# A change to a kernel

A Trainium2 kernel in raw Bass. Each change is traced through the code before it is run; then its result is given, and at the end why.

## The inputs

From the reference program:

~~~python
kernel_name = 'mk_macaron_d1_jaxref_r4_98a085'
_drawn_inputs = setup_inputs
def setup_inputs(seed: int=0):
    np.random.seed(seed)
    _w = jnp.asarray
    def _L0_attn_setup():
        import jax, jax.numpy as jnp
        import numpy as np
        B, T = (4, 512)
        D_MODEL = 256
        N_HEADS = 8
        HEAD_DIM = 64
        KV_LRANK = 64
        def _orthogonalize_per_head(w):
            chunks = w.reshape(N_HEADS, HEAD_DIM, D_MODEL)
            def ns(m):
                A = m @ m.T
                Bm = 1.5 * jnp.eye(HEAD_DIM, dtype=m.dtype) - 0.5 * A
                return Bm @ m
            return jax.vmap(ns)(chunks).reshape(w.shape)
        key = jax.random.key(seed)
        ks = jax.random.split(key, 6)
        def lin(k, out_dim, in_dim):
            bound = 1.0 / np.sqrt(in_dim)
            return jax.random.uniform(k, (out_dim, in_dim), jnp.float32, -bound, bound)
        Wq = _orthogonalize_per_head(lin(ks[0], N_HEADS * HEAD_DIM, D_MODEL))
        return {'x': jax.random.normal(ks[1], (B, T, D_MODEL), jnp.float32), 'Wq': Wq, 'Wkv_down': lin(ks[2], KV_LRANK, D_MODEL), 'Wk_up': lin(ks[3], N_HEADS * HEAD_DIM, KV_LRANK), 'Wv_up': lin(ks[4], N_HEADS * HEAD_DIM, KV_LRANK), 'Wo': lin(ks[5], D_MODEL, N_HEADS * HEAD_DIM)}
    _L0_attn_in = _L0_attn_setup()
    def _L0_ffn_setup():
        import jax, jax.numpy as jnp
        import numpy as np
        B, S, H, I, E = (2, 1024, 256, 128, 8)
        key = jax.random.key(seed)
        ks = jax.random.split(key, 5)
        scale_h = 1.0 / np.sqrt(H)
        scale_i = 1.0 / np.sqrt(I)
        return {'hidden_states': jax.random.normal(ks[0], (B, S, H), dtype=jnp.float32), 'gate_w': jax.random.normal(ks[1], (E, H), dtype=jnp.float32) * scale_h, 'w_gate': jax.random.normal(ks[2], (E, I, H), dtype=jnp.float32) * scale_h, 'w_up': jax.random.normal(ks[3], (E, I, H), dtype=jnp.float32) * scale_h, 'w_down': jax.random.normal(ks[4], (E, H, I), dtype=jnp.float32) * scale_i}
    _L0_ffn_in = _L0_ffn_setup()
    _d = {'L0_attn_x': _L0_attn_in['x'], 'L0_attn_Wq': _L0_attn_in['Wq'], 'L0_attn_Wkv_down': _L0_attn_in['Wkv_down'], 'L0_attn_Wk_up': _L0_attn_in['Wk_up'], 'L0_attn_Wv_up': _L0_attn_in['Wv_up'], 'L0_attn_Wo': _L0_attn_in['Wo'], 'L0_ffn_gate_w': _L0_ffn_in['gate_w'], 'L0_ffn_w_gate': _L0_ffn_in['w_gate'], 'L0_ffn_w_up': _L0_ffn_in['w_up'], 'L0_ffn_w_down': _L0_ffn_in['w_down']}
    _x0 = _d['L0_attn_x']
    _d['L0_attn_x'] = jax.random.normal(jax.random.fold_in(jax.random.key(seed), 1), (4, 1024, 256), dtype=_x0.dtype)
    del _x0
    return _d
def setup_inputs(seed=0):
    import zlib
    import numpy as np
    out = dict(_drawn_inputs(seed))
    spreads = {}
    factors = {'L0_attn_Wq': 3.989,
     'L0_attn_Wkv_down': 4.05,
     'L0_attn_Wk_up': 3.821,
     'L0_attn_Wv_up': 3.5,
     'L0_attn_Wo': 3.448}
    for name, (base, spread) in spreads.items():
        noise = np.random.default_rng([zlib.crc32(name.encode()), seed]).standard_normal(out[name].shape)
        drawn = base * np.exp(spread * noise) if base else spread * noise
        out[name] = jnp.asarray(drawn.astype(out[name].dtype))
    for name, factor in factors.items():
        out[name] = (out[name] * factor).astype(out[name].dtype)
    return out
~~~

## The kernel

This version passes the check below. Parts that the changes do not touch are left out, as marked.

~~~python
from contextlib import ExitStack
import concourse.bass as bass
from concourse import mybir
from concourse.alu_op_type import AluOpType as ALU
ACT = mybir.ActivationFunctionType
F32 = mybir.dt.float32
F32R = mybir.dt.float32r
I32 = mybir.dt.int32
AX_X = mybir.AxisListType.X
ds = bass.ds
P = 128
D = 256
DC = D // P
BATCH = 4
SEQ = 1024
TOK = BATCH * SEQ
NT = TOK // P
HEADS = 8
HD = 64
PAIRS = HEADS // 2
EXPERTS = 8
INNER = 128
SLOT_TILES = NT + EXPERTS
SLOTS = SLOT_TILES * P
EPS = 1e-5
SCALE = HD ** -0.5
HALF = 512
QT = SEQ // P
KT = SEQ // P
STEPS = 2 * KT
MAXES = 2 * QT * 2
LOADS = 4
RING = 4
A_STEPS = (5, 7)
def build(nc, x_in, gate_t, w_gu, w_dn, w_q, w_k, w_v, w_o_t, w_kvd, out):
    with ExitStack() as ctx:
        def sb(name, shape, dt=F32):
            return ctx.enter_context(nc.sbuf_tensor(name, shape, dt))
        sems = {}
        def sem(name):
            if name not in sems:
                sems[name] = ctx.enter_context(nc.semaphore(name))
            return sems[name]
        sorted_x = nc.dram_tensor("sorted_x", [SLOTS, D], F32, kind="Internal").ap()
        sorted_y = nc.dram_tensor("sorted_y", [SLOTS, D], F32, kind="Internal").ap()
# ... lines 46 to 56 left out
        ident = sb("ident", [P, P])
        before = sb("before", [P, P])
        ones = sb("ones", [P, P])
# ... lines 60 to 70 left out
        top_q = sb("top_q", [P, 2 * QT])
        shift_q = sb("shift_q", [P, 4 * QT])
        shift_t = sb("shift_t", [4 * QT, P], F32R)
        denom = sb("denom", [P, 2, 4])
        inv_denom = sb("inv_denom", [P, 2, 4])
        xn_t = arena_a[:, :].rearrange("p (c n) -> p c n", c=DC)
        gu_sb = arena_a[:, 0:4096].rearrange("p (e c n) -> p e c n", e=EXPERTS, c=DC)
        dn_sb = arena_a[:, 4096:6144].rearrange("p (e n) -> p e n", e=EXPERTS)
        def route_tmp(n):
            return arena_a[:, 6144 + n * 256:6144 + (n + 1) * 256].rearrange("p (t e) -> p t e", e=EXPERTS)
        att_o = arena_b[:, 0:4096].rearrange("p (h n) -> p h n", h=PAIRS)
        prob = arena_b[:, 4096:6144].rearrange("p (b a n) -> p b a n", b=2, a=2)
        prob_sum = arena_b[:, 6144:8192].rearrange("p (b a n) -> p b a n", b=2, a=2)
        take_at = [0]
        def take(n, w):
            a = take_at[0]
            take_at[0] += n * w
            return arena_b[:, a:a + n * w].rearrange("p (b n) -> p b n", b=n)
# ... lines 89 to 101 left out
        ps = [ctx.enter_context(nc.psum_tensor(f"ps{i}", [P, 2, HALF], F32)) for i in range(3)]
        ps_o = ctx.enter_context(nc.psum_tensor("ps_o", [P, HALF], F32))
        ps_x = ctx.enter_context(nc.psum_tensor("ps_x", [P, HALF], F32))
# ... lines 105 to 109 left out
        def x_tile(t):
            return x_res[:, ds(t * D, D)] if not isinstance(t, int) else x_res[:, t * D:(t + 1) * D]
        def each(eng, n, body):
            body(0, True)
            with eng.Fori(1, n) as i:
                body(i, False)
        block = ctx.enter_context(nc.Block())
        def pe_transposed(pe, tag, logits):
            def logit(i, k):
                n = 2 * i + k
                pe.wait_ge(sem(f"col_ready_{tag}"), n + 1)
                for j in range(2):
                    for c in range(DC):
                        last = nc.tensor.matmul(banks[2][:, ds((2 * n + j) * EXPERTS, EXPERTS)],
                                                x_col[:, k, j * D + c * P:j * D + (c + 1) * P], gate_w[:, c, :],
                                                start=(c == 0), stop=(c == DC - 1))
                last.then_inc(sem(f"logit_{tag}"), 1)
            def body(i, first):
                for k in range(2):
# ... lines 129 to 172 left out
        def link(ins):
            link_count[0] += 1
            ins.then_inc(sem("dve_link"), 1)
            nc.vector.wait_ge(sem("dve_link"), link_count[0])
        def tile_stats(t, tag):
            nc.vector.bn_stats(stats[:, ds(t, 1), :], x_tile(t)).then_inc(sem(f"stats_{tag}"), 1)
# ... lines 179 to 199 left out
        def act_std(act, tag):
            act.wait_ge(sem(f"var_{tag}"), 1)
            nc.scalar.activation(st[:, 3, :], st[:, 1, :], ACT.Sqrt).then_inc(sem(f"std_{tag}"), 1)
# ... lines 203 to 261 left out
        def pool_row0(pool, tag):
            row0 = arena_a[:, 6144 + 1400:6144 + 1400 + SLOT_TILES]
            pool.iota(row0, [[P, SLOT_TILES]], base=0, channel_multiplier=0,
                      allow_small_or_imprecise_dtypes=True).then_inc(sem(f"row0_{tag}"), 1)
        def pe_ranks(pe, tag):
            pe.wait_ge(sem(f"one_hot_{tag}"), 1)
            hot = route_tmp(0).rearrange("p t e -> p (t e)")
            nc.tensor.matmul(banks[3][:, 0:NT * EXPERTS], before[:, :], hot, start=True, stop=True) \
                .then_inc(sem(f"ranks_{tag}"), 1)
            nc.tensor.matmul(banks[4][:, 0:NT * EXPERTS], ones[:, :], hot, start=True, stop=True) \
                .then_inc(sem(f"ranks_{tag}"), 1)
        def act_exp_top(act, tag):
            act.wait_ge(sem(f"top_{tag}"), 1)
            nc.scalar.activation(st[:, 3, :], st[:, 7, :], ACT.Exp, scale=-1.0).then_inc(sem(f"exp_top_{tag}"), 1)
# ... lines 276 to 286 left out
        def pool_scatter(pool, tag):
            pool.wait_ge(sem("zero_filled"), 16)
            for t in range(NT):
                k = t % RING
                pool.wait_ge(sem(f"to_scatter_{tag}"), 2 * (t + 1))
                pool.indirect_dma_start(sorted_x[:, :], bass.IndirectOffsetOnAxis(ap=slot_now[:, k:k + 1], axis=0),
                                        rows_out[:, k, :], None).then_inc(sem(f"scattered{k}_{tag}"), 16)
# ... lines 294 to 296 left out
            def load(i, first):
                for k in range(RING):
                    t = RING * i + k
                    row = t * P if first else sp.snap(t * P)
                    if not first:
                        sp.wait_ge(sem(f"in_turned_{tag}"), t - RING + 1)
                    sp.dma_start(rows_in[:, k, :], sorted_x[ds(row, P), :]).then_inc(sem(f"in{k}_{tag}"), 16)
# ... lines 304 to 306 left out
        def old(t, n):
            return not isinstance(t, int) or t >= n
        def in_range(t):
            return not isinstance(t, int) or 0 <= t < SLOT_TILES
        def expert_tiles(eng, tile):
            groups = SLOT_TILES // RING
            for t in range(2 * RING):
                tile(t, t % RING)
            with eng.Fori(2, groups - 1) as i:
                for k in range(RING):
                    tile(RING * i + k, k)
            for t in range(SLOT_TILES - RING, SLOT_TILES + 3):
                tile(t, t % RING)
        def pe_experts(pe, tag):
            def turn(t, k):
                pe.wait_ge(sem(f"in{k}_{tag}"), 16 * (t // RING + 1) if isinstance(t, int) else (t - k) * 4 + 16)
                if old(t, 2):
                    pe.wait_ge(sem(f"in_copied_{tag}"), t - 1)
                for c in range(DC):
                    last = nc.tensor.transpose(banks[k % 2][:, c * P:(c + 1) * P], rows_in[:, k, c * P:(c + 1) * P],
                                               ident[:, :])
                last.then_inc(sem(f"in_turned_{tag}"), 1)
            def expert(t):
                return pe.value_load(tile_expert[0:1, ds(t, 1)], min_val=0, max_val=EXPERTS - 1)
# ... lines 331 to 340 left out
            def turn_hidden(t, k):
                pe.wait_ge(sem(f"hid_{tag}"), t + 1)
                if old(t, 2):
                    pe.wait_ge(sem(f"hid_copied_{tag}"), t - 1)
                nc.tensor.transpose(banks[4 + k % 2][:, 0:P], hid[:, k % 2, :], ident[:, :]) \
                    .then_inc(sem(f"hid_turned_{tag}"), 1)
            def down(t, k):
                e = expert(t)
                pe.wait_ge(sem(f"hid_copied_{tag}"), t + 1)
                if old(t, 2):
                    pe.wait_ge(sem(f"y_ready_{tag}"), t - 1)
                nc.tensor.matmul(banks[6 + k % 2][:, 0:D], hid_t[:, k % 2, :], arena_a[:, ds(e * D + 4096, D)],
                                 start=True, stop=True).then_inc(sem(f"down_{tag}"), 1)
# ... lines 354 to 368 left out
            def copy_in(t, k):
                act.wait_ge(sem(f"in_turned_{tag}"), t + 1)
                if old(t, 2):
                    act.wait_ge(sem(f"gate_up_{tag}"), t - 1)
                nc.scalar.activation(rows_t[:, k % 2, :], banks[k % 2][:, 0:D], ACT.Copy) \
                    .then_inc(sem(f"in_copied_{tag}"), 1)
            def silu(t, k):
                act.wait_ge(sem(f"gate_up_{tag}"), t + 1)
                if old(t, 2):
                    act.wait_ge(sem(f"hid_{tag}"), t - 1)
                nc.scalar.activation(silu_g[:, k % 2, :], banks[2 + k % 2][:, 0:INNER], ACT.Silu) \
                    .then_inc(sem(f"silu_{tag}"), 1)
            def store(t, k):
                row = t * P if isinstance(t, int) else act.snap(t * P)
                act.wait_ge(sem(f"y_ready_{tag}"), t + 1)
                act.dma_start(sorted_y[ds(row, P), :], y_rows[:, k, :]).then_inc(sem(f"y_stored{k}_{tag}"), 16)
            def tile(t, k):
                if in_range(t):
                    silu(t, k)
                if in_range(t + 2):
                    copy_in(t + 2, (k + 2) % RING)
                if in_range(t - 3):
                    store(t - 3, (k - 3) % RING)
# ... lines 392 to 395 left out
            def copy_hidden(t, k):
                dve.wait_ge(sem(f"hid_turned_{tag}"), t + 1)
                if old(t, 2):
                    dve.wait_ge(sem(f"down_{tag}"), t - 1)
                nc.vector.tensor_copy(hid_t[:, k % 2, :], banks[4 + k % 2][:, 0:P]) \
                    .then_inc(sem(f"hid_copied_{tag}"), 1)
            def gated(t, k):
                dve.wait_ge(sem(f"silu_{tag}"), t + 1)
                if old(t, 2):
                    dve.wait_ge(sem(f"hid_turned_{tag}"), t - 1)
                nc.vector.tensor_tensor(hid[:, k % 2, :], silu_g[:, k % 2, :], banks[2 + k % 2][:, INNER:2 * INNER],
                                        ALU.mult).then_inc(sem(f"hid_{tag}"), 1)
            def y_out(t, k):
                dve.wait_ge(sem(f"down_{tag}"), t + 1)
                if old(t, RING):
                    dve.wait_ge(sem(f"y_stored{k}_{tag}"), 16 * (t // RING) if isinstance(t, int) else (t - k) * 4)
                nc.vector.tensor_copy(y_rows[:, k, :], banks[6 + k % 2][:, 0:D]).then_inc(sem(f"y_ready_{tag}"), 1)
            def tile(t, k):
                if in_range(t - 2):
                    copy_hidden(t - 2, (k - 2) % RING)
                if in_range(t):
                    gated(t, k)
                if in_range(t - 2):
                    y_out(t - 2, (k - 2) % RING)
            expert_tiles(dve, tile)
        def pool_gather(pool, tag):
            for k in range(RING):
                pool.wait_ge(sem(f"y_stored{k}_{tag}"), 16 * (SLOT_TILES // RING))
            for t in range(NT):
                k = t % RING
                pool.wait_ge(sem(f"slot_back_{tag}"), t + 1)
                pool.indirect_dma_start(rows_out[:, k, :], None, sorted_y[:, :],
                                        bass.IndirectOffsetOnAxis(ap=slot_now[:, k:k + 1], axis=0)) \
                    .then_inc(sem(f"gathered{k}_{tag}"), 16)
# ... lines 430 to 450 left out
        def pe_queries(pe, slot, c, tokens, use):
            for d in range(DC):
                last = nc.tensor.matmul(ps_x[:, :], w_qk[:, d, slot, :], xn_t[:, d, ds(tokens, HALF)],
                                        start=(d == 0), stop=(d == DC - 1))
            last.then_inc(sem("q_made"), 1)
        def act_queries(act, slot, c, n):
            act.wait_ge(sem("q_made"), n + 1)
            for a in range(2):
                nc.scalar.activation(q_split[0:HD, slot, a, c * HALF:(c + 1) * HALF], ps_x[a * HD:(a + 1) * HD, :],
                                     ACT.Copy).then_inc(sem("q_hi"), 1)
        def dve_queries(dve, slot, c, n):
            for a in range(2):
                dve.wait_ge(sem("q_hi"), 2 * n + 2)
                nc.vector.tensor_tensor(q_split[HD:P, slot, a, c * HALF:(c + 1) * HALF], ps_x[a * HD:(a + 1) * HD, :],
                                        q_split[0:HD, slot, a, c * HALF:(c + 1) * HALF].bitcast(F32), ALU.subtract) \
                    .then_inc(sem("q_lo"), 1)
        def pe_max(pe, slot, m, key0, n, first):
            a, qt, half = m // (2 * QT), m // 2 % QT, m % 2
            if not first:
                pe.wait_ge(sem("max_taken"), n - 1)
            nc.tensor.matmul(ps_m[m % 2], q_split[:, slot, a, qt * P:(qt + 1) * P],
                             keys[:, 0, ds(key0 + half * HALF, HALF)], start=True, stop=True) \
                .then_inc(sem("max_scores"), 1)
        def dve_max(dve, m, n):
            dve.wait_ge(sem("max_scores"), n + 1)
            nc.vector.tensor_reduce(maxes[:, m:m + 1], ps_m[m % 2], AX_X, ALU.max).then_inc(sem("max_taken"), 1)
        def dve_shift(dve, n, u):
            dve.wait_ge(sem("max_taken"), n)
            pairs = maxes[:, :].rearrange("p (q h) -> p q h", h=2)
            hi = shift_q[:, :].rearrange("p (a s q) -> p a s q", a=2, s=2)
            nc.vector.tensor_tensor(top_q[:, :], pairs[:, :, 0], pairs[:, :, 1], ALU.max) \
                .then_inc(sem("shift_top"), 1)
            dve.wait_ge(sem("shift_top"), u + 1)
            top = top_q[:, :].rearrange("p (a q) -> p a q", a=2)
            if not isinstance(u, int) or u > 0:
                dve.wait_ge(sem("shift_turned"), u)
            nc.vector.tensor_scalar(hi[:, :, 0, :].bitcast(F32R), top, -1.0, None, ALU.mult) \
                .then_inc(sem("shift_hi"), 1)
            dve.wait_ge(sem("shift_hi"), u + 1)
            nc.vector.scalar_tensor_tensor(hi[:, :, 1, :].bitcast(F32R), top, -1.0, hi[:, :, 0, :],
                                           ALU.mult, ALU.subtract).then_inc(sem("shift_lo"), 1)
        def pe_shift(pe, u):
            pe.wait_ge(sem("shift_lo"), u + 1)
            nc.tensor.transpose(ps_x[0:4 * QT, 0:P], shift_q[:, :], ident[:, :]).then_inc(sem("shift_turned"), 1)
        def act_shift(act, u, b=None, p=None):
            act.wait_ge(sem("shift_turned"), u + 1)
            if b is not None:
                act.wait_ge(sem(f"shift_placed{p % 2}"), 32 * (2 * b + p // 2 + 1))
            nc.scalar.activation(shift_t[:, :], ps_x[0:4 * QT, 0:P], ACT.Copy).then_inc(sem("shift_copied"), 1)
        def sp_shift(sp, slot, u):
            sp.wait_ge(sem("shift_copied"), u + 1)
            for a in range(2):
                sp.dma_start(q_shift[HD:HD + 2, slot % 2, a, :].bitcast(F32),
                             shift_t[2 * QT * a:2 * QT * (a + 1), :].bitcast(F32)).then_inc(sem(f"shift_placed{slot % 2}"), 16)
        def sp_queries(sp, slot):
            sp.dma_start(q_shift[0:HD, slot % 2, :, :].bitcast(F32), q_split[0:HD, slot, :, :].bitcast(F32)).then_inc(sem(f"q_copied{slot % 2}"), 16)
        def pe_latents(pe):
            def make(j):
                if j >= 2:
                    pe.wait_ge(sem("lat_lo"), j - 1)
                for d in range(DC):
                    last = nc.tensor.matmul(banks[2 + j % 2], kvd[:, d, :], xn_t[:, d, j * HALF:(j + 1) * HALF],
                                            start=(d == 0), stop=(d == DC - 1))
                last.then_inc(sem("lat_made"), 1)
            pe.wait_ge(sem("col_ready_att"), NT // 2)
            make(0)
            for j in range(TOK // HALF):
# ... lines 518 to 522 left out
                for g in range(4):
                    last = nc.tensor.transpose(banks[4 + j % 2][:, g * P:(g + 1) * P],
                                               lat_f[:, j % 2, g * P:(g + 1) * P], ident[:, :])
                last.then_inc(sem("lat_turned"), 1)
        def act_latents(act):
            for j in range(TOK // HALF):
                act.wait_ge(sem("lat_made"), j + 1)
                if j >= 2:
                    act.wait_ge(sem("lat_turned"), j - 1)
                nc.scalar.activation(lat_f[:, j % 2, :], banks[2 + j % 2], ACT.Copy).then_inc(sem("lat_f"), 1)
                nc.scalar.activation(keys[:, 0, j * HALF:(j + 1) * HALF], banks[2 + j % 2], ACT.Copy) \
                    .then_inc(sem("lat_hi"), 1)
        def dve_latents(dve):
            for j in range(TOK // HALF):
                cols = slice(j * HALF, (j + 1) * HALF)
                dve.wait_ge(sem("lat_hi"), j + 1)
                nc.vector.tensor_tensor(keys[0:HD, 1, cols], banks[2 + j % 2][0:HD, :],
                                        keys[0:HD, 0, cols].bitcast(F32), ALU.subtract).then_inc(sem("lat_lo"), 1)
                dve.wait_ge(sem("lat_turned"), j + 1)
                nc.vector.tensor_copy(latent[:, 4 * j:4 * j + 4, :],
                                      banks[4 + j % 2].rearrange("p (g n) -> p g n", g=4)[:, :, 0:HD]) \
                    .then_inc(sem("lat_rows"), 1)
        def max_at(s):
            return min(5 * s // 2, MAXES)
        STEP_B = PAIRS * STEPS
        SUM_B = PAIRS * 2 * (KT - 1)
        def pe_attention(pe):
            pe.wait_ge(sem("lat_rows"), TOK // HALF)
            pe.wait_ge(sem("lat_lo"), TOK // HALF)
            for n in range(4):
                if n:
# ... lines 554 to 558 left out
            pe_shift(pe, 0)
            pe.wait_ge(sem("batch_ready"), 48)
            pe.wait_ge(sem("keys_fill"), 1)
            pe.wait_ge(sem("q_fill"), 1)
            with pe.Fori(0, BATCH) as b:
                bn = (b + 1) % BATCH
                def scores(p, s, a):
                    c, kt = s // KT, s % KT
                    n = p * STEPS + s
                    if n == 0 and a == 0:
                        pe.wait_ge(sem("batch_ready"), 48 * b + 48)
                    if n >= 2 and a == 0:
                        pe.wait_ge(sem("exp_done"), STEP_B * b + n - 1)
                    if s == 0 and a == 0:
                        pe.wait_ge(sem(f"q_copied{p % 2}"), 16 * (2 * b + p // 2 + 1))
                        pe.wait_ge(sem(f"shift_placed{p % 2}"), 32 * (2 * b + p // 2 + 1))
                    o = ps_s[n % 2][:, a, :]
                    q = slice(c * HALF, (c + 1) * HALF)
                    k = slice(kt * P, (kt + 1) * P)
                    nc.tensor.matmul(o, keys_now[:, 0, k], q_split[:, p, a, q], start=True, stop=False)
                    last = nc.tensor.matmul(o, keys_now[:, 1, k], q_shift[:, p % 2, a, q], start=False, stop=True)
                    if a == 1:
                        last.then_inc(sem("scored"), 1)
                def values(p, s):
                    c, kt = s // KT, s % KT
                    n = p * STEPS + s
                    pe.wait_ge(sem("exp_done"), STEP_B * b + n + 1)
                    if kt == 0 and p + c:
                        pe.wait_ge(sem("o_copied"), 2 * PAIRS * b + 2 * p + c)
                    for a in range(2):
                        src = prob_sum[:, c, a, :] if kt == 0 else prob[:, kt % 2, a, :]
                        last = nc.tensor.matmul(ps_o[a * HD:(a + 1) * HD, :], latent_now[:, kt, :], src,
                                                start=(kt == 0), stop=(kt == KT - 1))
                    last.then_inc(sem("valued"), 1)
                def turn_sum(p, c, a):
                    if a == 0:
                        pe.wait_ge(sem("summed"), SUM_B * b + (2 * p + c + 1) * (KT - 1))
                    if p + c + a:
                        pe.wait_ge(sem("denom"), 4 * PAIRS * b + 4 * p + 2 * c + a)
                    for g in range(4):
                        last = nc.tensor.transpose(ps_x[:, g * P:(g + 1) * P],
                                                   prob_sum[:, c, a, g * P:(g + 1) * P], ident[:, :])
                    last.then_inc(sem("sum_turned"), 1)
                def spread(p, c):
                    pe.wait_ge(sem("inv_denom"), 2 * PAIRS * b + 2 * p + c + 1)
                    for g in range(4):
                        for a in range(2):
                            last = nc.tensor.matmul(ps_x[a * HD:(a + 1) * HD, g * P:(g + 1) * P],
                                                    inv_denom[:, a, g:g + 1].to_broadcast([P, HD]), ident[:, :],
                                                    start=True, stop=True)
                    last.then_inc(sem("spread"), 1)
                for p in range(PAIRS):
                    wrap_m, wrap_a = p == PAIRS - 1, p >= PAIRS - 2
                    for s in range(STEPS):
                        todo = list(range(max_at(s), max_at(s + 1)))
                        def piece():
                            if todo:
                                m = todo.pop(0)
                                if m == 0:
                                    pe.wait_ge(sem("q_lo"), 4 * PAIRS * b + 4 * (p + 1) + 4)
                                pe_max(pe, (p + 1) % PAIRS, m, (bn if wrap_m else b) * SEQ,
                                       MAXES * PAIRS * b + MAXES * (p + 1) + m, False)
                        scores(p, s, 0)
                        piece()
                        scores(p, s, 1)
                        piece()
                        if p or s:
                            values(p - (s == 0), (s - 1) % STEPS)
                        piece()
                        if p and s in (2, 3):
                            turn_sum(p - 1, 1, s - 2)
                        if p and s == 4:
                            spread(p - 1, 1)
                        if s in A_STEPS:
                            c = A_STEPS.index(s)
                            n = 2 * PAIRS * b + 2 * (p + 2) + c
                            pe.wait_ge(sem("q_lo"), 2 * n)
                            if p:
                                pe.wait_ge(sem("normed"), 2 * PAIRS * b + 2 * p)
                            pe_queries(pe, (p + 2) % PAIRS, c, (bn if wrap_a else b) * SEQ + c * HALF, n)
                        if s in (10, 11):
                            if s == 10:
                                pe.wait_ge(sem("q_lo"), 4 * PAIRS * b + 4 * (p + 3))
                            turn_sum(p, 0, s - 10)
                        if s == 12:
                            spread(p, 0)
                        if s == 14:
                            pe.wait_ge(sem("normed"), 2 * PAIRS * b + 2 * p + 1)
                            pe_shift(pe, PAIRS * b + p + 1)
                values(PAIRS - 1, STEPS - 1)
                def project(t):
                    if t >= 2:
                        pe.wait_ge(sem("att_added"), QT * b + t - 1)
                    else:
                        pe.wait_ge(sem("max_taken"), MAXES * PAIRS * b + MAXES * (PAIRS + 1))
                    for p in range(PAIRS):
                        last = nc.tensor.matmul(ps_m[t % 2][:, 0:D], att_o[:, p, t * P:(t + 1) * P], w_vo[:, p, :],
                                                start=(p == 0), stop=(p == PAIRS - 1))
                    last.then_inc(sem("projected"), 1)
                for t in range(QT // 2):
                    project(t)
                pe.wait_ge(sem("shift_copied"), PAIRS * b + PAIRS + 1)
                turn_sum(PAIRS - 1, 1, 0)
                turn_sum(PAIRS - 1, 1, 1)
                spread(PAIRS - 1, 1)
                pe.wait_ge(sem("normed"), 2 * PAIRS * b + 2 * PAIRS)
                for t in range(QT // 2, QT):
                    project(t)
                pe.wait_ge(sem("att_added"), QT * b + QT)
        def act_attention(act):
            for n in range(4):
                act_queries(act, n // 2, n % 2, n)
            act_shift(act, 0)
            with act.Fori(0, BATCH) as b:
                def exps(p, s):
                    c, kt = s // KT, s % KT
                    n = p * STEPS + s
                    act.wait_ge(sem("scored"), STEP_B * b + n + 1)
                    k = 2 * p + c
                    if kt == 0:
                        if p:
                            act.wait_ge(sem("sum_turned"), 4 * PAIRS * b + 4 * (p - 1) + 2 * c + 2)
                    else:
                        g = k * (KT - 1) + kt - 1
                        used_sum = g - (1 if kt == 1 else 3 if kt == 2 else 2)
                        used_val = n - (2 if kt >= 3 else 2 if kt == 1 else 4)
                        if used_sum >= 0:
                            act.wait_ge(sem("summed"), SUM_B * b + used_sum + 1)
                            act.wait_ge(sem("valued"), STEP_B * b + used_val + 1)
                    dst = prob_sum[:, c, :, :] if kt == 0 else prob[:, kt % 2, :, :]
                    nc.scalar.activation(dst, ps_s[n % 2][:, :, :], ACT.Exp, scale=SCALE).then_inc(sem("exp_done"), 1)
                def copy_o(p, c):
                    act.wait_ge(sem("valued"), STEP_B * b + p * STEPS + (c + 1) * KT)
                    nc.scalar.activation(att_o[:, p, c * HALF:(c + 1) * HALF], ps_o[:, :], ACT.Copy) \
                        .then_inc(sem("o_copied"), 1)
                for p in range(PAIRS):
                    for s in range(STEPS):
                        exps(p, s)
                        if s == 0 and p:
                            copy_o(p - 1, 1)
                        if s == KT:
                            copy_o(p, 0)
                        if s in A_STEPS:
                            c = A_STEPS.index(s)
                            act_queries(act, (p + 2) % PAIRS, c, 2 * PAIRS * b + 2 * (p + 2) + c)
                        if s == 14:
                            act_shift(act, PAIRS * b + p + 1, b, p)
                copy_o(PAIRS - 1, 1)
        def dve_attention(dve):
            for n in range(4):
                dve_queries(dve, n // 2, n % 2, n)
            for m in range(MAXES):
                dve_max(dve, m, m)
            dve_shift(dve, MAXES, 0)
            with dve.Fori(0, BATCH) as b:
                def denoms(p, c, a):
                    n = 4 * PAIRS * b + 4 * p + 2 * c + a
                    dve.wait_ge(sem("sum_turned"), n + 1)
                    if a == 0 and p + c:
                        dve.wait_ge(sem("inv_denom"), 2 * PAIRS * b + 2 * p + c)
                    nc.vector.tensor_reduce(denom[:, a, :], ps_x[:, :].rearrange("p (g n) -> p g n", g=4), AX_X,
                                            ALU.add).then_inc(sem("denom"), 1)
                    if a == 1:
                        dve.wait_ge(sem("denom"), n + 1)
                        if p + c:
                            dve.wait_ge(sem("spread"), 2 * PAIRS * b + 2 * p + c)
                        nc.vector.reciprocal(inv_denom[:, :, :], denom[:, :, :]).then_inc(sem("inv_denom"), 1)
                def norm(p, c):
                    dve.wait_ge(sem("spread"), 2 * PAIRS * b + 2 * p + c + 1)
                    dve.wait_ge(sem("o_copied"), 2 * PAIRS * b + 2 * p + c + 1)
                    o = att_o[:, p, c * HALF:(c + 1) * HALF]
                    nc.vector.tensor_tensor(o, o, ps_x[:, :], ALU.mult).then_inc(sem("normed"), 1)
                for p in range(PAIRS):
                    for s in range(STEPS):
                        for m in range(max_at(s), max_at(s + 1)):
                            dve_max(dve, m, MAXES * PAIRS * b + MAXES * (p + 1) + m)
                        if p and s in (2, 3):
                            denoms(p - 1, 1, s - 2)
                        if p and s == 4:
                            norm(p - 1, 1)
                        if s in A_STEPS:
                            c = A_STEPS.index(s)
                            dve_queries(dve, (p + 2) % PAIRS, c, 2 * PAIRS * b + 2 * (p + 2) + c)
                        if s in (10, 11):
                            denoms(p, 0, s - 10)
                        if s == 12:
                            norm(p, 0)
                        if s == 13:
                            dve_shift(dve, MAXES * PAIRS * b + MAXES * (p + 2), PAIRS * b + p + 1)
                def add_projected(t):
                    dve.wait_ge(sem("projected"), QT * b + t + 1)
                    x = x_res[:, ds((b * QT + t) * D, D)]
                    nc.vector.tensor_tensor(x, x, ps_m[t % 2][:, 0:D], ALU.add).then_inc(sem("att_added"), 1)
                    dve.wait_ge(sem("att_added"), QT * b + t + 1)
                    tile_stats(b * QT + t, "f2")
                for t in range(QT // 2):
                    add_projected(t)
                denoms(PAIRS - 1, 1, 0)
                denoms(PAIRS - 1, 1, 1)
                norm(PAIRS - 1, 1)
                for t in range(QT // 2, QT):
                    add_projected(t)
            dve.wait_ge(sem("att_added"), NT)
        def pool_attention(pool):
            with pool.Fori(0, BATCH) as b:
                for p in range(PAIRS):
                    for c in range(2):
                        for kt in range(1, KT):
                            n = p * STEPS + c * KT + kt
                            k = 2 * p + c
                            pool.wait_ge(sem("exp_done"), STEP_B * b + n + 1)
                            if kt == 1:
                                pool.wait_ge(sem("valued"), STEP_B * b + n)
                            else:
                                pool.wait_ge(sem("summed"), SUM_B * b + k * (KT - 1) + kt - 1)
                            t = prob_sum[:, c, :, :].rearrange("p a n -> p (a n)")
                            nc.gpsimd.tensor_tensor(t, t, prob[:, kt % 2, :, :].rearrange("p a n -> p (a n)"), ALU.add) \
                                .then_inc(sem("summed"), 1)
        def sp_attention(sp):
            def batch(b, ready):
                key0, tile0 = (0, 0) if isinstance(b, int) else (sp.snap(b * SEQ), sp.snap(b * KT))
                ready()
                sp.dma_start(keys_now[:, 0, :].bitcast(F32), keys[:, 0, ds(key0, SEQ)].bitcast(F32)).then_inc(sem("batch_ready"), 16)
                sp.dma_start(keys_now[:, 1, :].bitcast(F32), keys[:, 1, ds(key0, SEQ)].bitcast(F32)).then_inc(sem("batch_ready"), 16)
                sp.dma_start(latent_now[:, :, :], latent[:, ds(tile0, KT), :]).then_inc(sem("batch_ready"), 16)
            sp.wait_ge(sem("lat_rows"), TOK // HALF)
            sp.wait_ge(sem("lat_lo"), TOK // HALF)
            sp.wait_ge(sem("keys_fill"), 1)
            batch(0, lambda: None)
            sp.wait_ge(sem("q_hi"), 8)
            sp.wait_ge(sem("q_fill"), 1)
            sp_queries(sp, 0)
            sp_shift(sp, 0, 0)
            with sp.Fori(0, BATCH) as b:
                for p in range(PAIRS):
                    if p:
                        sp.wait_ge(sem("scored"), STEP_B * b + STEPS * p)
                    sp_queries(sp, (p + 1) % PAIRS)
                    sp_shift(sp, (p + 1) % PAIRS, PAIRS * b + p + 1)
                def used_up():
                    sp.wait_ge(sem("valued"), STEP_B * b + STEP_B)
                batch((b + 1) % BATCH, used_up)
            sp.wait_ge(sem("batch_ready"), 48 * (BATCH + 1))
            for k in range(2):
                n = BATCH * PAIRS // 2 + 1 - k
                sp.wait_ge(sem(f"q_copied{k}"), 16 * n)
                sp.wait_ge(sem(f"shift_placed{k}"), 32 * n)
        @block.sync
        def _(sp):
# ... lines 808 to 812 left out
            sp.dma_start(sorted_x.rearrange("(n p) d -> p n d", p=P),
                         zeros.unsqueeze(1).to_broadcast([P, SLOT_TILES, D])).then_inc(sem("zero_filled"), 16)
            sp.dma_start(gu_sb, w_gu).then_inc(sem("experts_loaded_f1"), 16)
            sp.dma_start(dn_sb, w_dn).then_inc(sem("experts_loaded_f1"), 16)
# ... lines 817 to 829 left out
        def _(pool):
            def mask(dst, compare, name, fill, base):
                pool.affine_select(out=base, in_=base, pattern=[[-1, P]], compare_op=compare, fill=fill,
                                   base=0, channel_multiplier=1).then_inc(sem(name), 1)
            pool.memset(zeros, 0.0).then_inc(sem("zeroed"), 1)
            pool.memset(ones[:, :], 1.0).then_inc(sem("filled"), 1)
            pool.memset(ident[:, :], 0.0).then_inc(sem("filled"), 1)
            pool.memset(before[:, :], 0.0).then_inc(sem("filled"), 1)
            pool.wait_ge(sem("filled"), 3)
            mask(ident, ALU.not_equal, "masks", 1.0, ident[:, :])
            mask(before, ALU.is_ge, "masks", 1.0, before[:, :])
            pool.iota(small[:, 7, :], [[-1, EXPERTS]], base=EXPERTS, channel_multiplier=0,
                      allow_small_or_imprecise_dtypes=True).then_inc(sem("masks"), 1)
            pool_row0(pool, "f1")
            pool_scatter(pool, "f1")
# ... lines 845 to 926 left out
_OUT = ((BATCH, SEQ, D), "float32")
def kernel(L0_attn_x, L0_attn_Wq, L0_attn_Wkv_down, L0_attn_Wk_up, L0_attn_Wv_up, L0_attn_Wo,
# ... lines 929 to 932 left out
    def rows(w):
        w = np.asarray(w)
        return w.reshape(-1, P, w.shape[-1]).transpose(1, 0, 2)
# ... lines 936 to 949 left out
    args = [nc.dram_tensor(name, a.shape, F32, kind="ExternalInput").ap() for name, a in arrays.items()]
    out = nc.dram_tensor("out", _OUT[0], F32, kind="ExternalOutput").ap()
# ... lines 952 to 955 left out
~~~

## The check

Each version is built for the chip and then run in the instruction-level simulator with its race detector on. The run must end, and the outputs must be finite and agree with the reference within bounds. A version can fail by a data race, a semaphore race, a deadlock, NaN or inf, wrong values, a read of memory that it has not written, or a refusal by the build. The simulator fills memory that was never written with NaN and refuses most reads of bytes that still belong to an earlier tile. The race detector takes semaphore waits and drains, with what follows from them, as order. Queue order serves between TensorE's matmuls and transposes, except in the row-tile case below; on another engine it does not order a compute instruction's write after an earlier compute instruction's read, whatever the distance. It also counts as data races, when nothing orders them, two engines on one PSUM bank and 32-partition quadrant, reads included; two matmuls from different row tiles of one tiling mode into one bank and quadrant; and two Pool instructions in which different Q7 cores both read or both write the same 16 partitions, the cores being counted from each operand's start partition. A wait on an engine's compute instruction covers its earlier compute instructions. Most reads of SBUF or PSUM bytes last written under another tensor's name are refused, padding included.

## Change 1, to the kernel above

~~~diff
--- before.py
+++ after.py
@@ -71,8 +71,6 @@
         top_q = sb("top_q", [P, 2 * QT])
         shift_q = sb("shift_q", [P, 4 * QT])
         shift_t = sb("shift_t", [4 * QT, P], F32R)
-        denom = sb("denom", [P, 2, 4])
-        inv_denom = sb("inv_denom", [P, 2, 4])
         xn_t = arena_a[:, :].rearrange("p (c n) -> p c n", c=DC)
         gu_sb = arena_a[:, 0:4096].rearrange("p (e c n) -> p e c n", e=EXPERTS, c=DC)
         dn_sb = arena_a[:, 4096:6144].rearrange("p (e n) -> p e n", e=EXPERTS)
@@ -543,7 +541,7 @@
                                       banks[4 + j % 2].rearrange("p (g n) -> p g n", g=4)[:, :, 0:HD]) \
                     .then_inc(sem("lat_rows"), 1)
         def max_at(s):
-            return min(5 * s // 2, MAXES)
+            return min(3 * (s - (s > 3) - (s > 11)), MAXES)
         STEP_B = PAIRS * STEPS
         SUM_B = PAIRS * 2 * (KT - 1)
         def pe_attention(pe):
@@ -560,8 +558,12 @@
             pe.wait_ge(sem("batch_ready"), 48)
             pe.wait_ge(sem("keys_fill"), 1)
             pe.wait_ge(sem("q_fill"), 1)
-            with pe.Fori(0, BATCH) as b:
-                bn = (b + 1) % BATCH
+            def batch(b):
+                last_batch = isinstance(b, int)
+                def max_next(p):
+                    return not (last_batch and p == PAIRS - 1)
+                def queries_next(p):
+                    return not (last_batch and p >= PAIRS - 2)
                 def scores(p, s, a):
                     c, kt = s // KT, s % KT
                     n = p * STEPS + s
@@ -590,33 +592,22 @@
                         last = nc.tensor.matmul(ps_o[a * HD:(a + 1) * HD, :], latent_now[:, kt, :], src,
                                                 start=(kt == 0), stop=(kt == KT - 1))
                     last.then_inc(sem("valued"), 1)
-                def turn_sum(p, c, a):
-                    if a == 0:
-                        pe.wait_ge(sem("summed"), SUM_B * b + (2 * p + c + 1) * (KT - 1))
-                    if p + c + a:
-                        pe.wait_ge(sem("denom"), 4 * PAIRS * b + 4 * p + 2 * c + a)
-                    for g in range(4):
-                        last = nc.tensor.transpose(ps_x[:, g * P:(g + 1) * P],
-                                                   prob_sum[:, c, a, g * P:(g + 1) * P], ident[:, :])
-                    last.then_inc(sem("sum_turned"), 1)
-                def spread(p, c):
-                    pe.wait_ge(sem("inv_denom"), 2 * PAIRS * b + 2 * p + c + 1)
-                    for g in range(4):
-                        for a in range(2):
-                            last = nc.tensor.matmul(ps_x[a * HD:(a + 1) * HD, g * P:(g + 1) * P],
-                                                    inv_denom[:, a, g:g + 1].to_broadcast([P, HD]), ident[:, :],
-                                                    start=True, stop=True)
-                    last.then_inc(sem("spread"), 1)
+                def denominators(p, c):
+                    pe.wait_ge(sem("summed"), SUM_B * b + (2 * p + c + 1) * (KT - 1))
+                    for a in range(2):
+                        last = nc.tensor.matmul(ps_x[a * HD:(a + 1) * HD, :], ones[:, 0:HD], prob_sum[:, c, a, :],
+                                                start=True, stop=True)
+                    last.then_inc(sem("denoms"), 1)
                 for p in range(PAIRS):
                     wrap_m, wrap_a = p == PAIRS - 1, p >= PAIRS - 2
                     for s in range(STEPS):
-                        todo = list(range(max_at(s), max_at(s + 1)))
+                        todo = list(range(max_at(s), max_at(s + 1))) if max_next(p) else []
                         def piece():
                             if todo:
                                 m = todo.pop(0)
                                 if m == 0:
                                     pe.wait_ge(sem("q_lo"), 4 * PAIRS * b + 4 * (p + 1) + 4)
-                                pe_max(pe, (p + 1) % PAIRS, m, (bn if wrap_m else b) * SEQ,
+                                pe_max(pe, (p + 1) % PAIRS, m, (b + 1 if wrap_m else b) * SEQ,
                                        MAXES * PAIRS * b + MAXES * (p + 1) + m, False)
                         scores(p, s, 0)
                         piece()
@@ -625,24 +616,24 @@
                         if p or s:
                             values(p - (s == 0), (s - 1) % STEPS)
                         piece()
-                        if p and s in (2, 3):
-                            turn_sum(p - 1, 1, s - 2)
-                        if p and s == 4:
-                            spread(p - 1, 1)
-                        if s in A_STEPS:
+                        if p and s == 2:
+                            if max_next(p - 1):
+                                pe.wait_ge(sem("shift_copied"), PAIRS * b + p + 1)
+                            denominators(p - 1, 1)
+                        if s in A_STEPS and queries_next(p):
                             c = A_STEPS.index(s)
                             n = 2 * PAIRS * b + 2 * (p + 2) + c
                             pe.wait_ge(sem("q_lo"), 2 * n)
                             if p:
                                 pe.wait_ge(sem("normed"), 2 * PAIRS * b + 2 * p)
-                            pe_queries(pe, (p + 2) % PAIRS, c, (bn if wrap_a else b) * SEQ + c * HALF, n)
-                        if s in (10, 11):
-                            if s == 10:
+                            pe_queries(pe, (p + 2) % PAIRS, c, (b + 1 if wrap_a else b) * SEQ + c * HALF, n)
+                        if s == 10:
+                            if queries_next(p):
                                 pe.wait_ge(sem("q_lo"), 4 * PAIRS * b + 4 * (p + 3))
-                            turn_sum(p, 0, s - 10)
-                        if s == 12:
-                            spread(p, 0)
-                        if s == 14:
+                            else:
+                                pe.wait_ge(sem("normed"), 2 * PAIRS * b + 2 * p)
+                            denominators(p, 0)
+                        if s == 14 and max_next(p):
                             pe.wait_ge(sem("normed"), 2 * PAIRS * b + 2 * p + 1)
                             pe_shift(pe, PAIRS * b + p + 1)
                 values(PAIRS - 1, STEPS - 1)
@@ -650,26 +641,34 @@
                     if t >= 2:
                         pe.wait_ge(sem("att_added"), QT * b + t - 1)
                     else:
-                        pe.wait_ge(sem("max_taken"), MAXES * PAIRS * b + MAXES * (PAIRS + 1))
+                        pe.wait_ge(sem("max_taken"), MAXES * PAIRS * b + MAXES * (PAIRS + (not last_batch)))
                     for p in range(PAIRS):
                         last = nc.tensor.matmul(ps_m[t % 2][:, 0:D], att_o[:, p, t * P:(t + 1) * P], w_vo[:, p, :],
                                                 start=(p == 0), stop=(p == PAIRS - 1))
                     last.then_inc(sem("projected"), 1)
+                pe.wait_ge(sem("normed"), 2 * PAIRS * b + 2 * PAIRS - 1)
                 for t in range(QT // 2):
                     project(t)
-                pe.wait_ge(sem("shift_copied"), PAIRS * b + PAIRS + 1)
-                turn_sum(PAIRS - 1, 1, 0)
-                turn_sum(PAIRS - 1, 1, 1)
-                spread(PAIRS - 1, 1)
+                if not last_batch:
+                    pe.wait_ge(sem("shift_copied"), PAIRS * b + PAIRS + 1)
+                denominators(PAIRS - 1, 1)
                 pe.wait_ge(sem("normed"), 2 * PAIRS * b + 2 * PAIRS)
                 for t in range(QT // 2, QT):
                     project(t)
                 pe.wait_ge(sem("att_added"), QT * b + QT)
+            with pe.Fori(0, BATCH - 1) as b:
+                batch(b)
+            batch(BATCH - 1)
         def act_attention(act):
             for n in range(4):
                 act_queries(act, n // 2, n % 2, n)
             act_shift(act, 0)
-            with act.Fori(0, BATCH) as b:
+            def batch(b):
+                last_batch = isinstance(b, int)
+                def max_next(p):
+                    return not (last_batch and p == PAIRS - 1)
+                def queries_next(p):
+                    return not (last_batch and p >= PAIRS - 2)
                 def exps(p, s):
                     c, kt = s // KT, s % KT
                     n = p * STEPS + s
@@ -677,7 +676,7 @@
                     k = 2 * p + c
                     if kt == 0:
                         if p:
-                            act.wait_ge(sem("sum_turned"), 4 * PAIRS * b + 4 * (p - 1) + 2 * c + 2)
+                            act.wait_ge(sem("denoms"), 2 * PAIRS * b + 2 * (p - 1) + c + 1)
                     else:
                         g = k * (KT - 1) + kt - 1
                         used_sum = g - (1 if kt == 1 else 3 if kt == 2 else 2)
@@ -698,52 +697,47 @@
                             copy_o(p - 1, 1)
                         if s == KT:
                             copy_o(p, 0)
-                        if s in A_STEPS:
+                        if s in A_STEPS and queries_next(p):
                             c = A_STEPS.index(s)
                             act_queries(act, (p + 2) % PAIRS, c, 2 * PAIRS * b + 2 * (p + 2) + c)
-                        if s == 14:
+                        if s == 14 and max_next(p):
                             act_shift(act, PAIRS * b + p + 1, b, p)
                 copy_o(PAIRS - 1, 1)
+            with act.Fori(0, BATCH - 1) as b:
+                batch(b)
+            batch(BATCH - 1)
         def dve_attention(dve):
             for n in range(4):
                 dve_queries(dve, n // 2, n % 2, n)
             for m in range(MAXES):
                 dve_max(dve, m, m)
             dve_shift(dve, MAXES, 0)
-            with dve.Fori(0, BATCH) as b:
-                def denoms(p, c, a):
-                    n = 4 * PAIRS * b + 4 * p + 2 * c + a
-                    dve.wait_ge(sem("sum_turned"), n + 1)
-                    if a == 0 and p + c:
-                        dve.wait_ge(sem("inv_denom"), 2 * PAIRS * b + 2 * p + c)
-                    nc.vector.tensor_reduce(denom[:, a, :], ps_x[:, :].rearrange("p (g n) -> p g n", g=4), AX_X,
-                                            ALU.add).then_inc(sem("denom"), 1)
-                    if a == 1:
-                        dve.wait_ge(sem("denom"), n + 1)
-                        if p + c:
-                            dve.wait_ge(sem("spread"), 2 * PAIRS * b + 2 * p + c)
-                        nc.vector.reciprocal(inv_denom[:, :, :], denom[:, :, :]).then_inc(sem("inv_denom"), 1)
+            def batch(b):
+                last_batch = isinstance(b, int)
+                def max_next(p):
+                    return not (last_batch and p == PAIRS - 1)
+                def queries_next(p):
+                    return not (last_batch and p >= PAIRS - 2)
                 def norm(p, c):
-                    dve.wait_ge(sem("spread"), 2 * PAIRS * b + 2 * p + c + 1)
-                    dve.wait_ge(sem("o_copied"), 2 * PAIRS * b + 2 * p + c + 1)
+                    n = 2 * PAIRS * b + 2 * p + c
+                    dve.wait_ge(sem("denoms"), n + 1)
+                    nc.vector.reciprocal(ps_x[:, :], ps_x[:, :]).then_inc(sem("inverted"), 1)
+                    dve.wait_ge(sem("inverted"), n + 1)
+                    dve.wait_ge(sem("o_copied"), n + 1)
                     o = att_o[:, p, c * HALF:(c + 1) * HALF]
                     nc.vector.tensor_tensor(o, o, ps_x[:, :], ALU.mult).then_inc(sem("normed"), 1)
                 for p in range(PAIRS):
                     for s in range(STEPS):
-                        for m in range(max_at(s), max_at(s + 1)):
+                        for m in range(max_at(s), max_at(s + 1)) if max_next(p) else ():
                             dve_max(dve, m, MAXES * PAIRS * b + MAXES * (p + 1) + m)
-                        if p and s in (2, 3):
-                            denoms(p - 1, 1, s - 2)
-                        if p and s == 4:
+                        if p and s == 3:
                             norm(p - 1, 1)
-                        if s in A_STEPS:
+                        if s in A_STEPS and queries_next(p):
                             c = A_STEPS.index(s)
                             dve_queries(dve, (p + 2) % PAIRS, c, 2 * PAIRS * b + 2 * (p + 2) + c)
-                        if s in (10, 11):
-                            denoms(p, 0, s - 10)
-                        if s == 12:
+                        if s == 11:
                             norm(p, 0)
-                        if s == 13:
+                        if s == 13 and max_next(p):
                             dve_shift(dve, MAXES * PAIRS * b + MAXES * (p + 2), PAIRS * b + p + 1)
                 def add_projected(t):
                     dve.wait_ge(sem("projected"), QT * b + t + 1)
@@ -753,14 +747,15 @@
                     tile_stats(b * QT + t, "f2")
                 for t in range(QT // 2):
                     add_projected(t)
-                denoms(PAIRS - 1, 1, 0)
-                denoms(PAIRS - 1, 1, 1)
                 norm(PAIRS - 1, 1)
                 for t in range(QT // 2, QT):
                     add_projected(t)
+            with dve.Fori(0, BATCH - 1) as b:
+                batch(b)
+            batch(BATCH - 1)
             dve.wait_ge(sem("att_added"), NT)
         def pool_attention(pool):
-            with pool.Fori(0, BATCH) as b:
+            def batch(b):
                 for p in range(PAIRS):
                     for c in range(2):
                         for kt in range(1, KT):
@@ -774,6 +769,9 @@
                             t = prob_sum[:, c, :, :].rearrange("p a n -> p (a n)")
                             nc.gpsimd.tensor_tensor(t, t, prob[:, kt % 2, :, :].rearrange("p a n -> p (a n)"), ALU.add) \
                                 .then_inc(sem("summed"), 1)
+            with pool.Fori(0, BATCH - 1) as b:
+                batch(b)
+            batch(BATCH - 1)
         def sp_attention(sp):
             def batch(b, ready):
                 key0, tile0 = (0, 0) if isinstance(b, int) else (sp.snap(b * SEQ), sp.snap(b * KT))
@@ -789,18 +787,21 @@
             sp.wait_ge(sem("q_fill"), 1)
             sp_queries(sp, 0)
             sp_shift(sp, 0, 0)
-            with sp.Fori(0, BATCH) as b:
-                for p in range(PAIRS):
+            def pairs(b, last_batch):
+                for p in range(PAIRS - last_batch):
                     if p:
                         sp.wait_ge(sem("scored"), STEP_B * b + STEPS * p)
                     sp_queries(sp, (p + 1) % PAIRS)
                     sp_shift(sp, (p + 1) % PAIRS, PAIRS * b + p + 1)
+            with sp.Fori(0, BATCH - 1) as b:
+                pairs(b, False)
                 def used_up():
                     sp.wait_ge(sem("valued"), STEP_B * b + STEP_B)
-                batch((b + 1) % BATCH, used_up)
-            sp.wait_ge(sem("batch_ready"), 48 * (BATCH + 1))
+                batch(b + 1, used_up)
+            pairs(BATCH - 1, True)
+            sp.wait_ge(sem("batch_ready"), 48 * BATCH)
             for k in range(2):
-                n = BATCH * PAIRS // 2 + 1 - k
+                n = BATCH * PAIRS // 2
                 sp.wait_ge(sem(f"q_copied{k}"), 16 * n)
                 sp.wait_ge(sem(f"shift_placed{k}"), 32 * n)
         @block.sync
~~~

### Trace

1. Hunks in order.
   - SBUF tensors `denom` and `inv_denom` go.
   - `max_at` gets a new schedule for the max pieces (banks `ps_m`, semaphores `max_scores`, `max_taken`).
   - PE: `Fori(0, BATCH)` becomes three looped batches plus `batch(BATCH - 1)` with an int. `turn_sum` and `spread` become `denominators` (`ps_x`, `ones`, `prob_sum`, semaphore `denoms`). Wrap-around queries, maxes and shift are skipped in the last batch. `project` gets new waits.
   - ACT: same split; the `prob_sum` reuse wait moves from `sum_turned` to `denoms`.
   - DVE: `denoms()` goes; `norm` does a reciprocal in place on `ps_x` (semaphore `inverted`).
   - Pool: loop split only.
   - SP: `pairs`, one fewer prefetch, new final counts.

2. `max_at`: are all 32 maxes covered with at most three per step, since `piece()` runs three times? Values for s = 0..14 are 0, 3, 6, 9, 9, 12, 15, 18, 21, 24, 27, 30, 30, 32, 32. Steps 3, 11 and 13 have none, step 12 has two, and the total is 32. `dve_shift` at s=13 waits for `max_taken` after the last at s=12. Complete.

3. Arithmetic of `denominators`. Stationary `ones[:, 0:HD]` is [128, 64] and moving `prob_sum[:, c, a, :]` is [128, 512], so the output [64, 512] in `ps_x` is one bank. Each output row holds the sum over the 128 keys in the partitions, for every query column. That is the layout of `att_o`, with head a on rows 64a to 64a+63. The two matmuls start at partitions 0 and 64 with K=128 on both, so they are column tiles and not row tiles. `start=True` on the second clears other quadrants only, as the Trainium skill's PSUM page has it. The values are right.

4. Who writes `ones` before this read? `pool.memset(ones[:, :], 1.0)` in the preamble, and `pe_ranks` for f1 already reads it on PE before attention. The PE wait for it stands in a left-out part; PE already used the same tensor in f1, and no printed line rewrites it.

5. `nc.vector.reciprocal(ps_x[:, :], ps_x[:, :])`: one PSUM input, fp32 PSUM output, VectorE, which is legal. The next multiply reads it: does a wait separate them? `inverted >= n+1`. Norms run in the order (p,0), (p,1), so n = 8b+2p+c matches the count. The multiply has `o` in SBUF and one PSUM operand.

6. `ps_x` hand-overs, middle pair p=1, b=1.
   - At s=2 the earlier user is the shift of pair 0, u = 4+1 = 5. PE waits `shift_copied >= 4+1+1 = 6`, which is that copy. Then `denominators(0,1)`; DVE norm gives `normed = 8+2 = 10`.
   - At s=5 PE waits `normed >= 8+2`, then writes queries; s=7 waits `q_lo >= 2n`, and each `q_lo` follows both ACT halves, because `dve_queries` waits `q_hi >= 2n+2`.
   - At s=10 it waits `q_lo >= 16+16 = 32`; groups so far are 4+8+4 = 16, two each, 32. Then `denominators(1,0)`.
   - At s=14 it waits `normed >= 8+3 = 11`, and shifts.
   Each PE write follows the last reader, so no bank conflict.

7. First trip, p=0, b=0: queries at s=5 have no `normed` wait. Who read `ps_x` last? `act_shift(0)`; `scores` at s=0 waited `shift_placed0 >= 32`, and that DMA follows `shift_copied >= 1`. For p=0, b=1, PE ended batch 0 on `shift_copied >= 5` and `normed >= 8`. Covered.

8. Last batch, b=3. At p=2 there are no queries; s=10 takes the else branch, `normed >= 24+4 = 28`, which is norm(1,1). At p=3, s=2 `max_next(2)` is true, so `shift_copied >= 15` covers u=14. s=10 waits `normed >= 30`, norm(2,1). s=14 is skipped by PE, ACT and DVE alike. Then `normed >= 31` before `project(0)` covers norm(3,0), both for `att_o` and for `denominators(3,1)`, which has no shift before it. All guarded.

9. DVE write after its own earlier read of `ps_x`: the reciprocal follows an earlier multiply or query subtraction on the same queue, and queue order does not serve there. The chain is `normed` or `q_lo` to PE, then `denoms` to DVE. Step 6 and step 8 show PE waiting on each before the next `denominators`, so the chain is complete.

10. `prob_sum` reuse. `exps(p,0)` waits `denoms >= 8b+2(p-1)+1`, posted at s=10 of pair p-1; `exps(p,8)` waits for one more, posted at s=2 of pair p. For p=0, b>0 there is no wait, but `scored >= 64b+1` comes from a PE matmul after `att_added >= 8b`, hence after all denominators. Pool's sums finished before, through the `summed` wait: (2p+c+1)*7 is the group's last.

11. Could a cycle form? DVE at s=3 has only `norm(p-1,1)`: it needs `denoms` from PE s=2 and `o_copied` from ACT s=0. PE at s=2 needs `summed`, which Pool reaches from pair p-1 exps, and `shift_copied` from ACT s=14 of pair p-1. At s=11 DVE needs PE s=10, and PE there needs `q_lo` from DVE s=7. The maxes of DVE s=8..10 are issued by PE before that wait. At s=14 PE needs the norm of DVE s=11 and `shift_lo` of s=13. ACT s=14 needs PE s=14 after its own exp. Every edge points backwards.

12. Tail. PE issues project 0..3, `denominators(3,1)`, then project 4..7; DVE adds 0..3, norms, adds 4..7. The orders agree. `project(0)` in the last batch waits `max_taken >= 32*(12+4) = 512`; maxes made are 32 + 3*128 + 96 = 512. Exact.

13. Last-batch counts elsewhere. m=0 at p=2 waits `q_lo >= 48+12+4 = 64`; groups are 4+24+4 = 32, giving 64. Non-last wraps use `b + 1`, at most 3, inside keys and `xn_t`.

14. SP: `batch(b + 1, used_up)` runs three times, so `batch_ready` ends at 48+144 = 192 = 48*BATCH, and scores of b=3 wait 192. Even slots: 1+6+1 = 8 copies; odd: 6+2 = 8; n = 8. `scores(3,0,0)` at b=3 waits 16*8. `sp_shift` last uses u=15, and `shift_copied` reaches 16 (u=0..15, pair 3 skipped). `pairs(3, True)` p=0 has no wait, but `used_up` (`valued >= 192`) precedes it, so the `q_shift` slot is free.

15. Int `b` in `tile_stats`, `x_tile`, `dve_shift` and `act_shift` goes through branches that accept ints. Left-out lines after attention cannot be judged; no printed line waits on a removed semaphore or a removed wrap-around.

16. Weighing: no fault was found. The riskiest new access is the in-place reciprocal on `ps_x` against PE's next write, closed by the `normed` waits at s=5, s=10 (else branch), s=14 and the tail. The forecast is a pass.

Verdict before the run: it passes the check (chance of passing: 88 in 100).

### Result

The version passed the check.

## Why change 1 passed

A near version failed with a data race:

~~~text
PsumBankConflict: PSUM bank conflict (core 0): PE WRITE(ps_x) and the earlier DVE READ(ps_x) both use PSUM bank 7, partitions 0-31, and nothing orders them: the earlier instruction is DVE instruction #1197 and engine PE is only synchronized with DVE instructions through #1195.
Prior Instruction I-3462 : DVE TensorTensor wait:S[o_copied]>=30 out=[dt.float32@arena_b_set+2560:[[8192, 128], [1, 512]]] in=[dt.float32@arena_b_set+2560:[[8192, 128], [1, 512]], dt.float32@ps_x_set:[[512, 128], [1, 512]]] op=AluOpType.mult  update:S[normed]++1
[cut]
~~~

From that version to this one:

~~~diff
--- before.py
+++ after.py
@@ -618,4 +618,6 @@
                         piece()
                         if p and s == 2:
+                            if max_next(p - 1):
+                                pe.wait_ge(sem("shift_copied"), PAIRS * b + p + 1)
                             denominators(p - 1, 1)
                         if s in A_STEPS and queries_next(p):
@@ -627,6 +629,8 @@
                             pe_queries(pe, (p + 2) % PAIRS, c, (b + 1 if wrap_a else b) * SEQ + c * HALF, n)
                         if s == 10:
-                            if not last_batch or p < PAIRS - 2:
+                            if queries_next(p):
                                 pe.wait_ge(sem("q_lo"), 4 * PAIRS * b + 4 * (p + 3))
+                            else:
+                                pe.wait_ge(sem("normed"), 2 * PAIRS * b + 2 * p)
                             denominators(p, 0)
                         if s == 14 and max_next(p):
@@ -643,10 +647,9 @@
                                                 start=(p == 0), stop=(p == PAIRS - 1))
                     last.then_inc(sem("projected"), 1)
+                pe.wait_ge(sem("normed"), 2 * PAIRS * b + 2 * PAIRS - 1)
                 for t in range(QT // 2):
                     project(t)
                 if not last_batch:
                     pe.wait_ge(sem("shift_copied"), PAIRS * b + PAIRS + 1)
-                else:
-                    pe.wait_ge(sem("normed"), 2 * PAIRS * b + 2 * PAIRS - 1)
                 denominators(PAIRS - 1, 1)
                 pe.wait_ge(sem("normed"), 2 * PAIRS * b + 2 * PAIRS)
~~~

`ps_x` is one PSUM bank that PE refills after VectorE has inverted it and multiplied by it. The easiest place to break is pair 3 of the last batch. There are no new queries there, so no `q_lo` wait, and no maxes, so no `max_taken` wait. Without these, nothing printed before `denominators(3, 0)` makes PE wait for `norm(2, 1)`.

The line that closes it is `pe.wait_ge(sem("normed"), 2 * PAIRS * b + 2 * p)` in the `else` at `s == 10`. With b=3, p=3 it asks for 30, and the thirtieth `normed` is norm index 24+4+1 = 29.

The near version had no `else` at `s == 10`. Its message names a multiply waiting `o_copied>=30` on `arena_b_set+2560`, which is 2*1024+512: `norm(2, 1)` of batch 3. The PE write is cut off, but is likely `denominators(3, 0)`. Pair 2 also lacked that wait, yet `pe_max` there waits on `max_taken`, which covers the earlier `norm(1, 1)`.

The rule, from the check and the PSUM page, is that two engines may not use one bank and quadrant unordered. In the kernel before the change, `q_lo`, awaited in every pair, protected the refill at `s == 10`.

The skill page says such an overlap raises an error on the chip. No chip run is shown; not run.

The trace in hindsight. The forecast was right. Step 8 decided it: it closed pair 3 with `normed >= 30`, norm(2,1), the exact pair of the near version's message, and step 16 ranked that hand-over first.

Step 8 has two false details. "`shift_copied >= 15` covers u=14" is wrong: 12+3+1 = 16, covering u=15, as step 14 itself counts. "s=14 is skipped by PE, ACT and DVE alike" is wrong for DVE, whose skipped shift stands at `s == 13`. Neither changes the conclusion.

Step 4 rested on a left-out wait for `ones`, and step 15 left the code after attention open; the pass settles both for the simulator.

To carry over. When a last iteration is peeled and optional work is skipped, list the waits that went with that work, and check which of them also ordered the reuse of a shared PSUM bank.
